# A change to a kernel

A Trainium2 kernel in raw Bass for eight cores. Each change is traced through the code before it is run; then its result is given, and at the end why.

## The inputs

The reference program's inputs, by name, type and shape, before any split over the cores:

~~~text
x: float32 [8, 512, 256]
ctx_1024: float32 [8, 1024, 256]
mask_BxSxS2_if1: int32 [8, 512, 1024]
L0_xattn_w_q: float32 [256, 256]
L0_xattn_b_q: float32 [256]
L0_xattn_w_k: float32 [256, 256]
L0_xattn_b_k: float32 [256]
L0_xattn_w_v: float32 [256, 256]
L0_xattn_b_v: float32 [256]
L0_xattn_w_o: float32 [256, 256]
L0_xattn_b_o: float32 [256]
L0_ffn_w_gate: float32 [704, 256]
L0_ffn_w_up: float32 [704, 256]
L0_ffn_w_down: float32 [256, 704]
~~~

## The kernel

This version passes the check below.

~~~python
import numpy as np
def build(nc, io):
    from concourse import mybir
    from contextlib import ExitStack
    f32, bf16, i32 = mybir.dt.float32, mybir.dt.bfloat16, mybir.dt.int32
    ALU, ACT, AX = mybir.AluOpType, mybir.ActivationFunctionType, mybir.AxisListType
    P = 128
    TT, D = io["x"].shape[1:]
    S = TT * P
    S2 = io["ctx"].shape[3] * 2
    H, DK = 16, 16
    KT = S2 // P
    DC = D // P
    HM = P // DK
    MT = H // HM
    PAR = 2
    GH = P // 32
    G = MT * PAR
    SETS = G * KT
    RING = 6
    NPROB = 3
    BLK = 16
    I = io["w_gate_up"].shape[1] // DC // 2
    IK = io["w_down"].shape[1] // D
    IW = [min(P, I - P * k) for k in range(IK)]
    CH = [256, 256, I - 512]
    HIDOFF = [0, 256, 512]
    GUOFF = [0, 512, 1024]
    CUT = 384
    PARTS = ((0, CUT), (CUT, I))
    EPS = 1e-5
    NEG = -1e9
    ROOM = 40.0
    SCALE = DK ** -0.5
    MAGIC = 1.5 * 2.0 ** 22
    QSTEPS = 9
    UNTIE = 1.0 - 2.0 ** -22
    WPIECE = 704
    NWP = DC * 2 * I // WPIECE
    DPIECE = IK * D // 2
    WARM = 11
    def gate_up(t):
        return [("gu", t, ch) for ch in range(len(CH))]
    def turned(t):
        return [("th", t, part) for part in range(2)]
    F_STEPS = [("op", 0), ("op", 1), ("op", 2), ("op", 3), ("tq", 0)] + gate_up(0) + [("tq", 1)] + gate_up(1) + turned(0) + \
        [("dn", 0), ("tq", 2)] + gate_up(2) + turned(1) + [("dn", 1), ("tq", 3)] + gate_up(3) + turned(2) + [("dn", 2)] + \
        turned(3) + [("dn", 3)]
    FI = {st: k for k, st in enumerate(F_STEPS)}
    GUS = [st for st in F_STEPS if st[0] == "gu"]
    BANKS = 8
    with ExitStack() as ctx:
        def sb(name, shape, dt=f32):
            return ctx.enter_context(nc.sbuf_tensor(name, shape, dt))
        def pb(name, shape, dt=f32):
            return ctx.enter_context(nc.psum_tensor(name, shape, dt))
        def sem(name):
            return ctx.enter_context(nc.semaphore(name))
        ident, ones8, ones = sb("ident", [P, P]), sb("ones8", [HM, P]), sb("ones", [P, 1])
        neghalf, warm = sb("neghalf", [P, 1]), sb("warm", [P, 512], bf16)
        primed = sb("primed", [P, 1])
        headsum, pm = sb("headsum", [P, HM], bf16), sb("pm", [P, PAR])
        bqk = sb("bqk", [P, 2 * MT])
        bv, bo = sb("bv", [P, D]), sb("bo", [P, D])
        wqT, wkT, wvT, woT = (sb(n, [P, DC, D]) for n in ("wqT", "wkT", "wvT", "woT"))
        wgu_raw, wguT = sb("wgu_raw", [P, DC * 2 * I]), sb("wguT", [P, DC, 2 * I])
        wd_raw, wdT = sb("wd_raw", [P, IK * D]), sb("wdT", [P, IK, D])
        xres, xn = sb("xres", [P, TT, D]), sb("xn", [P, TT, D])
        stat, mv, rstd = sb("stat", [P, TT, 6]), sb("mv", [P, TT, 2]), sb("rstd", [P, TT])
        xT, cT = sb("xT", [P, DC, S]), sb("cT", [P, 2, DC, 512])
        kT, qf = sb("kT", [P, MT, S2]), sb("qf", [P, MT, S])
        qz = sb("qz", [P, MT, PAR, S])
        ksq, qsq = sb("ksq", [P, MT, S2], bf16), sb("qsq", [P, MT, S], bf16)
        peak, bound, diag = sb("peak", [HM, MT, 3]), sb("bound", [HM, MT]), sb("diag", [HM, MT, HM])
        bsh = sb("bsh", [P, MT, HM])
        v_aug = sb("v_aug", [P, KT, H, DK + 1])
        prob = sb("prob", [P, NPROB, GH, S])
        oT, oden, oc = sb("oT", [P, S]), sb("oden", [P, S // 32]), sb("oc", [P, S])
        on = sb("on", [P, MT, S])
        mask_in, mins = sb("mask_in", [P, TT, S2], i32), sb("mins", [P, TT])
        flags, flagcol, flag_word = sb("flags", [P, 4]), sb("flagcol", [P, 1]), sb("flag_word", [1, 2], i32)
        g_mask, g_keep, g_prob, g_probT = (prob[:, k // 2, 2 * (k % 2):2 * (k % 2) + 2, :].rearrange("p a s -> p (a s)") for k in range(4))
        g_max, g_den = sb("g_max", [P, 2]), sb("g_den", [P, 2])
        g_v = mask_in[:, 0:2, :].rearrange("p t s -> p (t s)").bitcast(f32).rearrange("p (k e) -> p k e", k=KT)
        x2, y, xq = (sb(n, [P, TT, D]) for n in ("x2", "y", "xq"))
        hid, qm = sb("hid", [P, TT, I]), sb("qm", [P, 2, DPIECE])
        hqT, xqT = sb("hqT", [P, TT, IK, P]), sb("xqT", [P, TT, DC, P])
        stat2, mv2, negm = sb("stat2", [P, TT, 6]), sb("mv2", [P, TT, 2]), sb("negm", [P, TT])
        rstd2, rscale, rfac = sb("rstd2", [P, TT]), sb("rscale", [P, TT, 2]), sb("rfac", [P, 2])
        qsc, qrs = sb("qsc", [P, TT, (D + I) // BLK]), sb("qrs", [P, TT, (D + I) // BLK])
        wsc, wrs = (sb(n, [P, (DC * 2 * I + IK * D) // BLK]) for n in ("wsc", "wrs"))
        score = pb("score", [P, RING, S])
        o_ps, bankM = pb("o_ps", [P, S]), pb("bankM", [P, 512])
        def f_bank_of(k):
            u = k % BANKS
            return score[:, u, :] if u < RING else (o_ps, bankM)[u - RING][:]
        x_loaded = [sem(f"x_loaded{u}") for u in range(2)]
        ctx_loaded = [sem(f"ctx_loaded{u}") for u in range(2)]
        wk_loaded, wq_loaded, wv_loaded, wo_loaded, wd_loaded = (sem(f"w_{n}_loaded") for n in ("k", "q", "v", "o", "d"))
        bqk_loaded, bv_loaded, bo_loaded = (sem(f"b_{n}_loaded") for n in ("qk", "v", "o"))
        wgu_loaded = [sem(f"w_gu_loaded{u}") for u in range(2)]
        mask_loaded = [sem(f"mask_loaded{u}") for u in range(2)]
        id0, id_ready, head_cut, head_ready, neg_ready, vones_ready, o_zeroed, ones_ready, warm_ready, fac_ready = (
            sem(n) for n in ("id0", "id_ready", "head_cut", "head_ready", "neg_ready", "vones_ready", "o_zeroed",
                             "ones_ready", "warm_ready", "fac_ready"))
        mv_ready, eps_added, rstd_ready, xn_ready = (sem(n) for n in ("mv_ready", "eps_added", "rstd_ready", "xn_ready"))
        xt_filled, xt0_kept, xt1_kept = sem("xt_filled"), sem("xt0_kept"), sem("xt1_kept")
        k_filled, k_kept, k_squared = sem("k_filled"), sem("k_kept"), sem("k_squared")
        q_filled, q_kept, q_squared, qz_ready = (sem("q_" + n) for n in ("filled", "kept", "squared", "z_ready"))
        k1_filled, k1_kept, k1_squared = sem("k1_filled"), sem("k1_kept"), sem("k1_squared")
        n_filled, n_taken, diag_ready, b_filled, b_ready = (sem(n) for n in ("n_filled", "n_taken", "diag_ready", "b_filled", "b_ready"))
        v_filled, v_taken = sem("v_filled"), sem("v_taken")
        qk_done, exp_done, pv_done, o_free, o_norm = (sem(n) for n in ("qk_done", "exp_done", "pv_done", "o_free", "o_norm"))
        wgu_ready, wd_ready = sem("wgu_ready"), sem("wd_ready")
        flagcol_ready, fl_filled, flag_ready = (sem(n) for n in ("flagcol_ready", "fl_filled", "flag_ready"))
        g_loaded, g_score, g_free, g_shifted, g_exp, g_scaled, g_turned, g_copied, g_out, g_kept, dve_g = (
            sem("g_" + n) for n in ("loaded", "score", "free", "shifted", "exp", "scaled", "turned", "copied", "out", "kept", "dve"))
        f_filled, f_copied, f_taken, f_tanh, xres_ready, moments, mv2_ready, negm_ready, xc_ready = (
            sem(n) for n in ("f_filled", "f_copied", "f_taken", "f_tanh", "xres_ready", "moments", "mv2_ready", "negm_ready", "xc_ready"))
        eps2_added, rstd2_ready, rscale_ready, xq_ready, hq_ready = (
            sem(n) for n in ("eps2_added", "rstd2_ready", "rscale_ready", "xq_ready", "hq_ready"))
        y_stored, dve_chain, passed = sem("y_stored"), sem("dve_chain"), sem("passed")
        block = ctx.enter_context(nc.Block())
        def f_freed(eng, k):
            gu = F_STEPS[k][0] == "gu"
            eng.wait_ge(f_taken if gu else f_copied, sum((st[0] == "gu") == gu for st in F_STEPS[:k + 1]))
        def piece(k):
            if k < NWP:
                n, lo, raw, dst = WPIECE, k * WPIECE, wgu_raw, wguT[:].rearrange("p c n -> p (c n)")
                b = lo // BLK
            else:
                n, lo, raw, dst = DPIECE, (k - NWP) * DPIECE, wd_raw, wdT[:].rearrange("p k n -> p (k n)")
                b = (NWP * WPIECE + lo) // BLK
            return b, n // BLK, raw[:, lo:lo + n], dst[:, lo:lo + n]
        def blocks_of(ap):
            return ap.rearrange("p (k e) -> p k e", e=BLK)
        def each(ap):
            return ap.unsqueeze(2).to_broadcast([P, ap.shape[1], BLK])
        def stand(eng):
            eng.sem_inc(passed, 1)
        def alone(eng, s, value):
            eng.wait_ge(s, value)
            stand(eng)
        def flag_of(eng):
            alone(eng, flag_ready, 1)
            return eng.value_load(flag_word[0:1, 0:1], min_val=0, max_val=1)
        @block.sync
        def _(sp):
            def load(dst, src, s):
                sp.dma_start(dst, src).then_inc(s, 16)
            load(xres[:, 0:2, :], io["x"][:, 0:2, :], x_loaded[0])
            load(cT[:, 0], io["ctx"][:, 0], ctx_loaded[0])
            load(xres[:, 2:4, :], io["x"][:, 2:4, :], x_loaded[1])
            load(cT[:, 1], io["ctx"][:, 1], ctx_loaded[1])
            load(wvT[:], io["w_v"], wv_loaded)
            load(bv[:], io["b_v"].partition_broadcast(P), bv_loaded)
            for u in range(2):
                cols = slice(DC * I * u, DC * I * (u + 1))
                load(wgu_raw[:, cols], io["w_gate_up"][:, cols], wgu_loaded[u])
            load(bo[:], io["b_o"].partition_broadcast(P), bo_loaded)
            load(wd_raw[:], io["w_down"], wd_loaded)
            for u in range(2):
                load(mask_in[:, 2 * u:2 * u + 2, :], io["mask"][:, 2 * u:2 * u + 2, :], mask_loaded[u])
            load(woT[:], io["w_o"], wo_loaded)
            flag = flag_of(sp)
            with sp.If(flag > 0):
                alone(sp, o_norm, MT)
                for t in range(TT):
                    alone(sp, g_kept, H * t + 1)
                    load(g_mask.bitcast(i32), io["mask"][:, t, :], g_loaded)
                alone(sp, g_loaded, 16 * TT)
            out = io["out"].rearrange("(t p) d -> p t d", p=P)
            for t in range(TT):
                f_freed(sp, FI[("dn", t)])
                sp.dma_start(out[:, t, :], y[:, t, :]).then_inc(y_stored, 16)
            sp.wait_ge(y_stored, 16 * TT)
        @block.gpsimd
        def _(pool):
            nc.gpsimd.memset(ident[:], 0.0).then_inc(id0, 1)
            nc.gpsimd.memset(headsum[:], 1.0).then_inc(id0, 1)
            nc.gpsimd.memset(neghalf[:], -0.5).then_inc(neg_ready, 1)
            pool.wait_ge(id0, 2)
            nc.gpsimd.affine_select(out=ident[:], in_=ident[:], compare_op=ALU.not_equal, fill=1.0, base=0,
                                    pattern=[[-1, P]], channel_multiplier=1).then_inc(id_ready, 1)
            nc.gpsimd.affine_select(out=headsum[:], in_=headsum[:], compare_op=ALU.is_ge, fill=0.0,
                                    base=0, pattern=[[-DK, HM]], channel_multiplier=1).then_inc(head_cut, 1)
            pool.wait_ge(head_cut, 1)
            nc.gpsimd.affine_select(out=headsum[:], in_=headsum[:], compare_op=ALU.is_ge, fill=0.0,
                                    base=DK - 1, pattern=[[DK, HM]], channel_multiplier=-1).then_inc(head_ready, 1)
            nc.gpsimd.memset(rfac[:, 0:1], 1.0 / 6.0).then_inc(fac_ready, 1)
            nc.gpsimd.memset(rfac[:, 1:2], UNTIE).then_inc(fac_ready, 1)
            nc.gpsimd.memset(v_aug[:, :, :, DK:DK + 1], 1.0).then_inc(vones_ready, 1)
            def inv_std(var, out, added, ready, n):
                nc.gpsimd.tensor_scalar(out, var, EPS, None, ALU.add).then_inc(added, 1)
                pool.wait_ge(added, n + 1)
                nc.gpsimd.tensor_tensor(out, out, neghalf[:].to_broadcast([P, out.shape[1]]), ALU.pow).then_inc(ready, 1)
            pool.wait_ge(neg_ready, 1)
            for u in range(2):
                pool.wait_ge(mv_ready, u + 1)
                inv_std(mv[:, 2 * u:2 * u + 2, 1], rstd[:, 2 * u:2 * u + 2], eps_added, rstd_ready, u)
            pool.wait_ge(xn_ready, TT)
            pool.wait_ge(bo_loaded, 16)
            for t in range(TT):
                nc.gpsimd.tensor_tensor(xres[:, t, :], xres[:, t, :], bo[:], ALU.add).then_inc(xres_ready, 1)
            pool.wait_ge(fac_ready, 2)
            for t in range(TT):
                pool.wait_ge(mv2_ready, t + 1)
                inv_std(mv2[:, t, 1:2], rstd2[:, t:t + 1], eps2_added, rstd2_ready, t)
                pool.wait_ge(rstd2_ready, t + 1)
                nc.gpsimd.tensor_tensor(rscale[:, t, :], rfac[:], rstd2[:, t:t + 1].to_broadcast([P, 2]), ALU.mult).then_inc(rscale_ready, 1)
        @block.scalar
        def _(act):
            def load(dst, src, s):
                act.dma_start(dst, src).then_inc(s, 16)
            load(wkT[:], io["w_k"], wk_loaded)
            load(bqk[:], io["b_qk"], bqk_loaded)
            load(wqT[:], io["w_q"], wq_loaded)
            act.wait_ge(ones_ready, 1)
            nc.scalar.activation(primed[:], ones[:], ACT.Exp)
            def keep_k(half):
                act.wait_ge(k_filled, half + 1)
                if half == 0:
                    act.wait_ge(bqk_loaded, 16)
                nc.scalar.activation(kT[:, 0, 512 * half:512 * (half + 1)], score[:, 4 + half, :], ACT.Identity,
                                     bias=bqk[:, MT:MT + 1]).then_inc(k_kept, 1)
            def square_k(half):
                act.wait_ge(k_kept, half + 1)
                cols = slice(512 * half, 512 * (half + 1))
                nc.scalar.activation(ksq[:, 0, cols], kT[:, 0, cols], ACT.Square).then_inc(k_squared, 1)
            keep_k(0)
            act.wait_ge(xt_filled, 1)
            nc.scalar.copy(xT[:, 0, :], score[:, 0, :]).then_inc(xt0_kept, 1)
            square_k(0)
            keep_k(1)
            square_k(1)
            act.wait_ge(q_filled, 1)
            nc.scalar.activation(qf[:, 0, :], score[:, 2, :], ACT.Identity, bias=bqk[:, 0:1]).then_inc(q_kept, 1)
            act.wait_ge(q_kept, 1)
            nc.scalar.activation(qsq[:, 0, :], qf[:, 0, :], ACT.Square).then_inc(q_squared, 1)
            for s in range(GH * SETS):
                t, j = divmod(s, GH)
                m, par = divmod(t // KT, PAR)
                act.wait_ge(qk_done, s + 1)
                if s % (GH * KT * PAR) == 0:
                    act.wait_ge(b_ready, m + 1)
                if t >= NPROB:
                    act.wait_ge(pv_done, t - NPROB + 1)
                h = PAR * j + par
                nc.scalar.activation(prob[:, t % NPROB, j, :], score[:, s % RING, :], ACT.Exp, scale=SCALE,
                                     bias=bsh[:, m, h:h + 1]).then_inc(exp_done, 1)
            flag = flag_of(act)
            with act.If(flag > 0):
                for r in range(H * TT):
                    alone(act, g_shifted, r + 1)
                    nc.scalar.activation(g_prob, g_prob, ACT.Exp, bias=g_max[:, 1:2], scale=SCALE,
                                         accum_out=g_den[:, 0:1]).then_inc(g_exp, 1)
            for st in F_STEPS:
                k, kind, t = FI[st], st[0], st[1]
                bank = f_bank_of(k)
                act.wait_ge(f_filled, k + 1)
                if kind == "op":
                    act.wait_ge(moments, t + 1)
                    act.wait_ge(negm_ready, t + 1)
                    nc.scalar.activation(xq[:, t, :], bank[:, 0:D], ACT.Identity, bias=negm[:, t:t + 1]).then_inc(xc_ready, 1)
                    nc.scalar.copy(x2[:, t, :], bank[:, 0:D]).then_inc(f_copied, 1)
                elif kind == "dn":
                    nc.scalar.copy(y[:, t, :], bank[:, 0:D]).then_inc(f_copied, 1)
                elif kind == "tq":
                    nc.scalar.copy(xqT[:, t], bank[:, 0:D].rearrange("p (c s) -> p c s", c=DC)).then_inc(f_copied, 1)
                elif kind == "gu":
                    n, o = CH[st[2]], HIDOFF[st[2]]
                    nc.scalar.activation(hid[:, t, o:o + n], bank[:, 0:n], ACT.Tanh, scale=0.5).then_inc(f_tanh, 1)
                elif st[2] == 0:
                    nc.scalar.copy(hqT[:, t, 0:3, :].rearrange("p k t -> p (k t)"), bank[:, 0:3 * P]).then_inc(f_copied, 1)
                else:
                    nc.scalar.copy(hqT[:, t, 3:5, :].rearrange("p k t -> p (k t)"), bank[:, 0:2 * P])
                    nc.scalar.copy(hqT[0:IW[5], t, 5, :], bank[0:IW[5], 2 * P:3 * P]).then_inc(f_copied, 1)
        @block.vector
        def _(dve):
            count = [0]
            def link(ins):
                count[0] += 1
                ins.then_inc(dve_chain, 1)
                dve.wait_ge(dve_chain, count[0])
            def round_stage(k, v, sc, rs, m, pre):
                if k == 0:
                    return nc.vector.tensor_reduce(sc, blocks_of(v), AX.X, ALU.max, apply_absolute_value=True)
                if k == 1:
                    return nc.vector.tensor_scalar(sc, sc, pre[0], 1e-12, ALU.mult, ALU.max)
                if k == 2:
                    return nc.vector.reciprocal(rs, sc)
                if k == 3:
                    return nc.vector.scalar_tensor_tensor(blocks_of(v), blocks_of(v), pre[1], each(rs), ALU.mult, ALU.mult)
                if k == 4:
                    return nc.vector.tensor_scalar(m.bitcast(i32), v.bitcast(i32), 0x7F800000, None, ALU.bitwise_and)
                if k == 5:
                    return nc.vector.tensor_scalar(m, m, 1.0, MAGIC, ALU.max, ALU.mult)
                if k == 6:
                    return nc.vector.tensor_tensor(v, v, m, ALU.add)
                if k == 7:
                    return nc.vector.tensor_tensor(v, v, m, ALU.subtract)
                return nc.vector.tensor_tensor(blocks_of(v), blocks_of(v), each(sc), ALU.mult)
            def rounded(tiles, ready, lag=0):
                done = [0] * len(tiles)
                for step in range(QSTEPS + lag * (len(tiles) - 1)):
                    for i, (v, sc, rs, m, pre) in enumerate(tiles):
                        k = step - lag * i
                        if 0 <= k < QSTEPS:
                            if k > 0:
                                dve.wait_ge(dve_chain, done[i])
                            ins = round_stage(k, v, sc, rs, m, pre)
                            if k == QSTEPS - 1:
                                ins.then_inc(ready, 1)
                            else:
                                count[0] += 1
                                done[i] = count[0]
                                ins.then_inc(dve_chain, 1)
            def weight(ks):
                u = ks[0] // 2
                dve.wait_ge(wgu_loaded[u] if u < 2 else wd_loaded, 16)
                tiles = []
                for i, k in enumerate(ks):
                    b, nb, raw, _ = piece(k)
                    tiles.append((raw, wsc[:, b:b + nb], wrs[:, b:b + nb], qm[:, i, 0:raw.shape[1]], (1.0 / 6.0, UNTIE)))
                rounded(tiles, dve_chain)
                count[0] += len(ks)
                dve.wait_ge(dve_chain, count[0])
                for k in ks:
                    _, _, raw, dst = piece(k)
                    nc.vector.transpose(dst, raw).then_inc(wgu_ready if k < NWP else wd_ready, 1)
            def normalise(u):
                dve.wait_ge(x_loaded[u], 16)
                for t in (2 * u, 2 * u + 1):
                    ins = nc.vector.bn_stats(stat[:, t, :], xres[:, t, :])
                link(ins)
                for t in (2 * u, 2 * u + 1):
                    ins = nc.vector.bn_aggr(mv[:, t, :], stat[:, t, :])
                ins.then_inc(mv_ready, 1)
            def scaled(u):
                dve.wait_ge(mv_ready, u + 1)
                dve.wait_ge(rstd_ready, u + 1)
                for t in (2 * u, 2 * u + 1):
                    nc.vector.tensor_scalar(xn[:, t, :], xres[:, t, :], mv[:, t, 0:1], rstd[:, t:t + 1],
                                            ALU.subtract, ALU.mult).then_inc(xn_ready, 1)
            def peak_of(n, m, col, bank):
                dve.wait_ge(n_filled, n)
                nc.vector.tensor_reduce(peak[:, m, col:col + 1], bank[0:HM, :], AX.X, ALU.max).then_inc(n_taken, 1)
            def spread(m):
                dve.wait_ge(n_taken, 3 * (m + 1))
                link(nc.vector.scalar_tensor_tensor(bound[:, m:m + 1], peak[:, m, 0:1], peak[:, m, 1:2], peak[:, m, 2:3],
                                                    ALU.max, ALU.add))
                nc.vector.tensor_scalar(diag[:, m, :], ident[0:HM, 0:HM], bound[:, m:m + 1], -0.5 * SCALE,
                                        ALU.mult, ALU.mult).then_inc(diag_ready, 1)
            def shifts(m):
                dve.wait_ge(b_filled, m + 1)
                nc.vector.tensor_copy(bsh[:, m, :], bankM[:, 0:HM]).then_inc(b_ready, 1)
            def parity(m):
                for par in range(PAR):
                    nc.vector.tensor_scalar(qz[:, m, par, :], qf[:, m, :], pm[:, par:par + 1], None, ALU.mult).then_inc(qz_ready, 1)
            def keep_v(kt):
                if kt == 0:
                    dve.wait_ge(bv_loaded, 16)
                    dve.wait_ge(vones_ready, 1)
                dve.wait_ge(v_filled, kt + 1)
                bank = score[:, 4 + kt, 0:D] if kt < 2 else bankM[:, 0:D]
                nc.vector.tensor_tensor(v_aug[:, kt, :, 0:DK], bank.rearrange("p (h e) -> p h e", e=DK),
                                        bv[:].rearrange("p (h e) -> p h e", e=DK), ALU.add).then_inc(v_taken, 1)
            def keep_k1(n):
                dve.wait_ge(k1_filled, n + 1)
                dst, sq = (kT[:, 1, 512 * n:512 * (n + 1)], ksq[:, 1, 512 * n:512 * (n + 1)]) if n < 2 else (qf[:, 1, :], qsq[:, 1, :])
                b = MT + 1 if n < 2 else 1
                nc.vector.tensor_scalar(dst, bankM[:], bqk[:, b:b + 1], None, ALU.add).then_inc(k1_kept, 1)
                dve.wait_ge(k1_kept, n + 1)
                nc.vector.tensor_tensor(sq, dst, dst, ALU.mult).then_inc(k1_squared, 1)
            def look(u):
                dve.wait_ge(mask_loaded[u], 16)
                for t in (2 * u, 2 * u + 1):
                    ins = nc.vector.tensor_reduce(mins[:, t:t + 1], mask_in[:, t, :], AX.X, ALU.min)
                link(ins)
            def flag_inputs():
                link(nc.vector.tensor_reduce(flags[:, 0:1], mins[:], AX.X, ALU.min))
                dve.wait_ge(b_ready, MT)
                link(nc.vector.tensor_reduce(flags[:, 1:2], bsh[:].rearrange("p m e -> p (m e)"), AX.X, ALU.min))
                link(nc.vector.tensor_scalar(flags[:, 2:3], flags[:, 0:1], 1.0, None, ALU.is_ge))
                link(nc.vector.tensor_scalar(flags[:, 3:4], flags[:, 1:2], -ROOM, None, ALU.is_ge))
                link(nc.vector.tensor_tensor(flagcol[:], flags[:, 2:3], flags[:, 3:4], ALU.mult))
                nc.vector.tensor_scalar(flagcol[:], flagcol[:], -1.0, 1.0, ALU.mult, ALU.add).then_inc(flagcol_ready, 1)
            def flag_out():
                dve.wait_ge(fl_filled, 1)
                link(nc.vector.tensor_scalar(flag_word[:, 0:1], bankM[0:1, 0:1], 0.5, None, ALU.is_gt))
                nc.vector.tensor_copy(flag_word[:, 1:2], flag_word[:, 0:1]).then_inc(flag_ready, 1)
            def o_step(g, q0=0, q1=S):
                m, par = divmod(g, PAR)
                dve.wait_ge(pv_done, KT * (g + 1))
                t1, t2 = (o[:, q0:q1].rearrange("p (c r) -> p c r", r=32) for o in (oT, oc))
                den = oden[:, q0 // 32:q1 // 32]
                turn = nc.vector.transpose(oT[:, q0:q1], o_ps[:, q0:q1])
                link(turn)
                if q1 == S:
                    dve.sem_inc(o_free, 1)
                link(nc.vector.reciprocal(den.unsqueeze(2), t1[:, :, DK:DK + 1]))
                link(nc.vector.tensor_tensor(t2[:, :, DK * par:DK * (par + 1)], t1[:, :, 0:DK],
                                             den.unsqueeze(2).to_broadcast([P, (q1 - q0) // 32, DK]), ALU.mult))
                if par == 1:
                    nc.vector.transpose(on[:, m, q0:q1], oc[:, q0:q1]).then_inc(o_norm, 1)
            def general(dve_flag):
                with dve.If(dve_flag > 0):
                    done = [0]
                    def chain(ins):
                        done[0] += 1
                        ins.then_inc(dve_g, 1)
                        alone(dve, dve_g, done[0])
                    alone(dve, o_norm, MT + 1)
                    chain(nc.vector.tensor_copy(g_v.rearrange("p k (h e) -> p k h e", e=DK), v_aug[:, :, :, 0:DK]))
                    for t in range(TT):
                        alone(dve, g_loaded, 16 * (t + 1))
                        chain(nc.vector.tensor_scalar(g_keep, g_mask.bitcast(i32), 0, None, ALU.not_equal))
                        neg = -NEG / SCALE
                        chain(nc.vector.tensor_scalar(g_mask, g_keep, neg, -neg, ALU.mult, ALU.add))
                        for h in range(H):
                            r, m, j, par = t * H + h, h // HM, h % HM // PAR, h % PAR
                            alone(dve, g_score, r + 1)
                            nc.vector.tensor_tensor(g_prob[:, 0:512], score[:, 0, :], g_keep[:, 0:512], ALU.mult)
                            nc.vector.tensor_tensor(g_prob[:, 512:S2], score[:, 1, :], g_keep[:, 512:S2], ALU.mult).then_inc(g_free, 1)
                            alone(dve, g_free, r + 1)
                            chain(nc.vector.tensor_tensor(g_prob, g_prob, g_mask, ALU.add))
                            chain(nc.vector.tensor_reduce(g_max[:, 0:1], g_prob, AX.X, ALU.max))
                            nc.vector.tensor_scalar(g_max[:, 1:2], g_max[:, 0:1], -SCALE, None, ALU.mult).then_inc(g_shifted, 1)
                            alone(dve, g_exp, r + 1)
                            chain(nc.vector.reciprocal(g_den[:, 1:2], g_den[:, 0:1]))
                            nc.vector.tensor_scalar(g_prob, g_prob, g_den[:, 1:2], None, ALU.mult).then_inc(g_scaled, 1)
                            alone(dve, g_turned, r + 1)
                            nc.vector.tensor_copy(g_probT[:, 0:512], score[:, 0, :])
                            nc.vector.tensor_copy(g_probT[:, 512:S2], score[:, 1, :]).then_inc(g_copied, 1)
                            alone(dve, g_out, r + 1)
                            rows, cols = slice(32 * j, 32 * j + 32), slice(t * P, (t + 1) * P)
                            if par == 0:
                                ins = nc.vector.tensor_scalar(on[rows, m, cols], score[rows, 2, 0:P], pm[rows, 0:1], None, ALU.mult)
                            else:
                                ins = nc.vector.scalar_tensor_tensor(on[rows, m, cols], score[rows, 2, 0:P], pm[rows, 1:2], on[rows, m, cols],
                                                                     ALU.mult, ALU.add)
                            ins.then_inc(g_kept, 1)
                            alone(dve, g_kept, r + 2)
                    dve.sem_inc(o_norm, 1)
            def project(t):
                k = FI[("op", t)]
                dve.wait_ge(f_filled, k + 1)
                nc.vector.bn_stats(stat2[:, t, :], f_bank_of(k)[:, 0:D]).then_inc(moments, 1)
                dve.wait_ge(moments, t + 1)
                nc.vector.bn_aggr(mv2[:, t, :], stat2[:, t, :]).then_inc(mv2_ready, 1)
                dve.wait_ge(mv2_ready, t + 1)
                nc.vector.tensor_scalar(negm[:, t:t + 1], mv2[:, t, 0:1], -1.0, None, ALU.mult).then_inc(negm_ready, 1)
            def inputs(ts, lag=0):
                nb = D // BLK
                tiles = []
                for i, t in enumerate(ts):
                    dve.wait_ge(xc_ready, t + 1)
                    dve.wait_ge(rscale_ready, t + 1)
                    tiles.append((xq[:, t, :], qsc[:, t, 0:nb], qrs[:, t, 0:nb], qm[:, i, 0:D], (rscale[:, t, 0:1], rscale[:, t, 1:2])))
                rounded(tiles, xq_ready, lag)
            def hidden(t, ch):
                k = FI[("gu", t, ch)]
                n, o = CH[ch], HIDOFF[ch]
                hg, bank = hid[:, t, o:o + n], f_bank_of(k)
                dve.wait_ge(f_tanh, GUS.index(("gu", t, ch)) + 1)
                link(nc.vector.scalar_tensor_tensor(hg, hg, 1.0, bank[:, 0:n], ALU.add, ALU.mult))
                nc.vector.scalar_tensor_tensor(hg, hg, 0.5, bank[:, n:2 * n], ALU.mult, ALU.mult).then_inc(f_taken, 1)
            def hidden_quantised(t):
                f_freed(dve, FI[("gu", t, 2)])
                b0 = D // BLK
                tiles = []
                for lo, hi in PARTS:
                    bs = slice(b0 + lo // BLK, b0 + hi // BLK)
                    tiles.append((hid[:, t, lo:hi], qsc[:, t, bs], qrs[:, t, bs], qm[:, t % 2, lo:hi], (1.0 / 6.0, UNTIE)))
                rounded(tiles, hq_ready)
            nc.vector.memset(warm[:], 0.0).then_inc(warm_ready, 1)
            nc.vector.memset(ones[:], 1.0).then_inc(ones_ready, 1)
            nc.vector.memset(ones8[:], 1.0).then_inc(ones_ready, 1)
            nc.vector.memset(o_ps[:], 0.0).then_inc(o_zeroed, 1)
            dve.sem_inc(g_kept, 1)
            dve.wait_ge(head_ready, 1)
            nc.vector.tensor_reduce(pm[:], headsum[:].rearrange("p (a b) -> p b a", b=PAR), AX.X, ALU.add)
            normalise(0)
            normalise(1)
            scaled(0)
            scaled(1)
            dve.wait_ge(xt_filled, 2)
            nc.vector.tensor_copy(xT[:, 1, :], score[:, 1, :]).then_inc(xt1_kept, 1)
            peak_of(1, 0, 0, bankM)
            dve.wait_ge(q_kept, 1)
            parity(0)
            peak_of(2, 0, 1, score[:, 3, :])
            peak_of(3, 0, 2, bankM)
            spread(0)
            keep_v(0)
            shifts(0)
            keep_v(1)
            keep_v(2)
            keep_v(3)
            keep_v(4)
            keep_v(5)
            keep_v(6)
            keep_v(7)
            weight((0, 1))
            o_step(0)
            keep_k1(0)
            weight((2, 3))
            keep_k1(1)
            keep_k1(2)
            dve.wait_ge(k1_kept, 3)
            parity(1)
            for n, col in ((4, 0), (5, 1), (6, 2)):
                peak_of(n, 1, col, bankM)
            spread(1)
            shifts(1)
            o_step(1)
            look(0)
            look(1)
            flag_inputs()
            flag_out()
            weight((4, 5))
            o_step(2)
            for q0 in range(0, S, 256):
                o_step(3, q0, q0 + 256)
            general(flag_of(dve))
            for t in range(TT):
                project(t)
            inputs((0, 1), 2)
            inputs((2, 3), 2)
            for t in range(TT):
                for ch in range(len(CH)):
                    hidden(t, ch)
                hidden_quantised(t)
        @block.tensor
        def _(pe):
            def mm(out, lhsT, rhs, start=True, stop=True):
                return nc.tensor.matmul(out, lhsT, rhs, start=start, stop=stop)
            def project_k(bank, m, half):
                for c in range(DC):
                    ins = mm(bank, wkT[:, c, m * P:(m + 1) * P], cT[:, half, c, :], c == 0, c == DC - 1)
                return ins
            def project_q(bank, m):
                for c in range(DC):
                    ins = mm(bank, wqT[:, c, m * P:(m + 1) * P], xT[:, c, :], c == 0, c == DC - 1)
                return ins
            def project_v(kt):
                if kt < 2:
                    pe.wait_ge(k_kept, kt + 1)
                elif kt == 2:
                    pe.wait_ge(b_ready, 1)
                else:
                    pe.wait_ge(v_taken, kt)
                if kt == 0:
                    pe.wait_ge(wv_loaded, 16)
                bank = score[:, 4 + kt, 0:D] if kt < 2 else bankM[:, 0:D]
                for c in range(DC):
                    ins = mm(bank, cT[:, kt // 4, c, kt % 4 * P:(kt % 4 + 1) * P], wvT[:, c, :], c == 0, c == DC - 1)
                ins.then_inc(v_filled, 1)
            def norms(bank, squares):
                mm(bank[0:HM, :], headsum[:], squares).then_inc(n_filled, 1)
            def qk(t):
                g, kt = divmod(t, KT)
                m, par = divmod(g, PAR)
                if t == 0:
                    pe.wait_ge(k_kept, 1)
                    pe.wait_ge(xt0_kept, 1)
                    pe.wait_ge(xt1_kept, 1)
                    pe.wait_ge(n_taken, 2)
                if t == 1:
                    pe.wait_ge(v_taken, 2)
                if t == 4:
                    pe.wait_ge(k_kept, 2)
                if kt == 0:
                    pe.wait_ge(qz_ready, 2 * m + par + 1)
                    if m == 1:
                        pe.wait_ge(k1_kept, 2)
                for j in range(GH):
                    rows = slice(32 * j, 32 * j + 32)
                    if GH * t + j >= RING:
                        pe.wait_ge(exp_done, GH * t + j - RING + 1)
                    mm(score[:, (GH * t + j) % RING, :], kT[rows, m, kt * P:(kt + 1) * P], qz[rows, m, par, :]).then_inc(qk_done, 1)
            def pv(t):
                g, kt = divmod(t, KT)
                m, par = divmod(g, PAR)
                if t == 0:
                    pe.wait_ge(o_zeroed, 1)
                if g == 0:
                    pe.wait_ge(v_taken, kt + 1)
                elif kt == 0:
                    pe.wait_ge(o_free, g)
                pe.wait_ge(exp_done, GH * (t + 1))
                for j in range(GH):
                    ins = mm(o_ps[32 * j:32 * j + DK + 1, :], v_aug[:, kt, HM * m + PAR * j + par, :], prob[:, t % NPROB, j, :],
                             kt == 0, kt == KT - 1)
                ins.then_inc(pv_done, 1)
            def f_step(st):
                k, kind, t = FI[st], st[0], st[1]
                bank = f_bank_of(k)
                if k >= BANKS:
                    f_freed(pe, k - BANKS)
                elif k == 0:
                    pe.wait_ge(exp_done, GH * SETS)
                elif k == RING:
                    pe.wait_ge(o_free, G)
                    pe.wait_ge(flag_ready, 1)
                if kind == "op":
                    pe.wait_ge(xres_ready, t + 1)
                    mm(bank[:, 0:D], ident[:], xres[:, t, :], True, False)
                    pe.wait_ge(wo_loaded, 16)
                    pe.wait_ge(o_norm, 2 + t // 2)
                    for j in range(DC):
                        ins = mm(bank[:, 0:D], on[:, j, t * P:(t + 1) * P], woT[:, j, :], False, j == DC - 1)
                elif kind == "tq":
                    pe.wait_ge(xq_ready, t + 1)
                    for j in range(DC):
                        ins = nc.tensor.transpose(bank[:, j * P:(j + 1) * P], xq[:, t, j * P:(j + 1) * P], ident[:])
                elif kind == "gu":
                    n, o = CH[st[2]], GUOFF[st[2]]
                    pe.wait_ge(wgu_ready, NWP)
                    f_freed(pe, FI[("tq", t)])
                    for j in range(DC):
                        ins = mm(bank[:, 0:2 * n], xqT[:, t, j, :], wguT[:, j, o:o + 2 * n], j == 0, j == DC - 1)
                elif kind == "th":
                    pe.wait_ge(hq_ready, 2 * t + st[2] + 1)
                    for i, j in enumerate(range(3 * st[2], 3 * st[2] + 3)):
                        ins = nc.tensor.transpose(bank[0:IW[j], i * P:(i + 1) * P], hid[:, t, j * P:j * P + IW[j]], ident[:])
                else:
                    f_freed(pe, FI[("op", t)])
                    mm(bank[:, 0:D], ident[:], x2[:, t, :], True, False)
                    pe.wait_ge(wd_ready, 2)
                    f_freed(pe, FI[("th", t, 0)])
                    for j in range(IK):
                        if j == 3:
                            f_freed(pe, FI[("th", t, 1)])
                        ins = mm(bank[:, 0:D], hqT[0:IW[j], t, j, :], wdT[0:IW[j], j, :], False, j == IK - 1)
                ins.then_inc(f_filled, 1)
            def general(flag):
                with pe.If(flag > 0):
                    alone(pe, exp_done, GH * SETS)
                    alone(pe, o_norm, MT + 1)
                    for t in range(TT):
                        for h in range(H):
                            r, m, j, par = t * H + h, h // HM, h % HM // PAR, h % PAR
                            rows = slice(32 * j, 32 * j + 32)
                            alone(pe, g_kept, r + 1)
                            for u in range(2):
                                ins = mm(score[:, u, :], qz[rows, m, par, t * P:(t + 1) * P], kT[rows, m, u * 512:(u + 1) * 512])
                            ins.then_inc(g_score, 1)
                            alone(pe, g_scaled, r + 1)
                            for k in range(KT):
                                ins = nc.tensor.transpose(score[:, k // 4, (k % 4) * P:(k % 4 + 1) * P], g_prob[:, k * P:(k + 1) * P], ident[:])
                            ins.then_inc(g_turned, 1)
                            alone(pe, g_copied, r + 1)
                            for k in range(KT):
                                ins = mm(score[rows, 2, 0:P], g_v[:, k, P * m + 32 * j:P * m + 32 * j + 32],
                                         g_probT[:, k * P:(k + 1) * P], k == 0, k == KT - 1)
                            ins.then_inc(g_out, 1)
                    alone(pe, g_kept, H * TT + 1)
            pe.wait_ge(warm_ready, 1)
            for _ in range(WARM):
                mm(bankM[:], warm[:, 0:P], warm[:])
            pe.wait_ge(wk_loaded, 16)
            pe.wait_ge(ctx_loaded[0], 16)
            project_k(score[:, 4, :], 0, 0).then_inc(k_filled, 1)
            pe.wait_ge(id_ready, 1)
            for c in range(DC):
                for t in range(TT):
                    pe.wait_ge(xn_ready, t + 1)
                    ins = nc.tensor.transpose(score[:, c, t * P:(t + 1) * P], xn[:, t, c * P:(c + 1) * P], ident[:])
                ins.then_inc(xt_filled, 1)
            pe.wait_ge(ctx_loaded[1], 16)
            project_k(score[:, 5, :], 0, 1).then_inc(k_filled, 1)
            pe.wait_ge(head_ready, 1)
            pe.wait_ge(k_squared, 1)
            norms(bankM, ksq[:, 0, 0:512])
            pe.wait_ge(wq_loaded, 16)
            pe.wait_ge(xt0_kept, 1)
            pe.wait_ge(xt1_kept, 1)
            project_q(score[:, 2, :], 0).then_inc(q_filled, 1)
            project_v(0)
            pe.wait_ge(k_squared, 2)
            norms(score[:, 3, :], ksq[:, 0, 512:S2])
            pe.wait_ge(q_squared, 1)
            pe.wait_ge(n_taken, 1)
            norms(bankM, qsq[:, 0, :])
            for t in range(SETS + 1):
                if t < SETS:
                    qk(t)
                if t == 0:
                    pe.wait_ge(ones_ready, 2)
                    pe.wait_ge(diag_ready, 1)
                    mm(bankM[:, 0:HM], ones8[:], diag[:, 0, :]).then_inc(b_filled, 1)
                    project_v(1)
                elif t < KT - 1:
                    project_v(t + 1)
                elif t in (KT, KT + 2):
                    if t == KT:
                        pe.wait_ge(v_taken, KT)
                    else:
                        pe.wait_ge(k1_kept, 1)
                    project_k(bankM[:], 1, (t - KT) // 2).then_inc(k1_filled, 1)
                elif t == KT + 3:
                    pe.wait_ge(k1_kept, 2)
                    project_q(bankM[:], 1).then_inc(k1_filled, 1)
                elif t in (KT + 4, KT + 5):
                    n = t - KT - 4
                    if n == 0:
                        pe.wait_ge(k1_kept, 3)
                    else:
                        pe.wait_ge(n_taken, 4)
                    pe.wait_ge(k1_squared, n + 1)
                    norms(bankM, ksq[:, 1, 512 * n:512 * (n + 1)])
                elif t == KT + 6:
                    pe.wait_ge(n_taken, 5)
                    pe.wait_ge(k1_squared, 3)
                    norms(bankM, qsq[:, 1, :])
                elif t == KT + 7:
                    pe.wait_ge(diag_ready, 2)
                    mm(bankM[:, 0:HM], ones8[:], diag[:, 1, :]).then_inc(b_filled, 1)
                elif t == 3 * KT - 2:
                    pe.wait_ge(flagcol_ready, 1)
                    mm(bankM[0:1, 0:1], flagcol[:], ones[:]).then_inc(fl_filled, 1)
                if t >= 1:
                    pv(t - 1)
            general(flag_of(pe))
            for st in F_STEPS:
                f_step(st)
def blocks(w):
    n, k = w.shape
    return np.ascontiguousarray(w.reshape(n // 32, 32, k // 128, 4, 32).transpose(3, 1, 2, 0, 4)).reshape(128, -1)
def chunked(w):
    k, n = w.shape
    return np.ascontiguousarray(w.reshape(k // 128, 128, n).transpose(1, 0, 2))
def laid_out(i):
    gate, up, down = (np.asarray(i["L0_ffn_w_" + n]) for n in ("gate", "up", "down"))
    cuts = [(lo, min(lo + 256, gate.shape[0])) for lo in range(0, gate.shape[0], 256)]
    gate_up = np.concatenate([w[lo:hi] for lo, hi in cuts for w in (gate, up)])
    filled = np.zeros((down.shape[0], -(-down.shape[1] // 128) * 128), down.dtype)
    filled[:, :down.shape[1]] = down
    shared = {"w_gate_up": blocks(gate_up), "w_down": blocks(filled)}
    for n in "qkvo":
        shared[f"w_{n}"] = chunked(np.asarray(i[f"L0_xattn_w_{n}"]).T)
    shared["b_qk"] = np.ascontiguousarray(np.concatenate([np.asarray(i[f"L0_xattn_b_{n}"]).reshape(-1, 128) for n in "qk"]).T)
    for n in "vo":
        shared[f"b_{n}"] = np.ascontiguousarray(i[f"L0_xattn_b_{n}"])
    per_core = []
    for c in range(i["x"].shape[0]):
        ctx = chunked(np.asarray(i["ctx_1024"][c]).T)
        per_core.append(dict(
            shared, x=chunked(np.asarray(i["x"][c])),
            ctx=np.ascontiguousarray(ctx.reshape(128, ctx.shape[1], 2, -1).transpose(0, 2, 1, 3)),
            mask=chunked(np.asarray(i["mask_BxSxS2_if1"][c]))))
    return per_core
def kernel(**inputs):
    import concourse.bacc as bacc
    from concourse import mybir
    from concourse.bass_utils import run_bass_kernel_spmd as run
    per_core = laid_out(inputs)
    nc = bacc.Bacc("TRN2", target_bir_lowering=False, num_devices=1)
    io = {name: nc.dram_tensor(name, a.shape, mybir.dt.from_np(a.dtype), kind="ExternalInput").ap()
          for name, a in per_core[0].items()}
    io["out"] = nc.dram_tensor("out", np.asarray(inputs["x"]).shape[1:], mybir.dt.float32, kind="ExternalOutput").ap()
    build(nc, io)
    r = run(nc, per_core, core_ids=list(range(len(per_core))))
    return np.stack([r.results[c]["out"] for c in range(len(per_core))])
~~~

## The check

Each version is built for the chip and then run in the instruction-level simulator with its race detector on. The run must end, and the outputs must be finite and agree with the reference within bounds. A version can fail by a data race, a semaphore race, a deadlock, NaN or inf, wrong values, a read of memory that it has not written, or a refusal by the build. The simulator fills memory that was never written with NaN and refuses most reads of bytes that still belong to an earlier tile. The race detector takes semaphore waits and drains, with what follows from them, as order. Queue order serves between TensorE's matmuls and transposes, except in the row-tile case below; on another engine it does not order a compute instruction's write after an earlier compute instruction's read, whatever the distance. It also counts as data races, when nothing orders them, two engines on one PSUM bank and 32-partition quadrant, reads included; two matmuls from different row tiles of one tiling mode into one bank and quadrant; and two Pool instructions in which different Q7 cores both read or both write the same 16 partitions, the cores being counted from each operand's start partition. A wait on an engine's compute instruction covers its earlier compute instructions. Most reads of SBUF or PSUM bytes last written under another tensor's name are refused, padding included.

## Change 1, to the kernel above

~~~diff
--- before.py
+++ after.py
@@ -72,7 +72,7 @@
         qz = sb("qz", [P, MT, PAR, S])
         ksq, qsq = sb("ksq", [P, MT, S2], bf16), sb("qsq", [P, MT, S], bf16)
         peak, bound, diag = sb("peak", [HM, MT, 3]), sb("bound", [HM, MT]), sb("diag", [HM, MT, HM])
-        bsh = sb("bsh", [P, MT, HM])
+        bsh = sb("bsh", [P, MT, 4])
         v_aug = sb("v_aug", [P, KT, H, DK + 1])
         prob = sb("prob", [P, NPROB, GH, S])
         oT, oden, oc = sb("oT", [P, S]), sb("oden", [P, S // 32]), sb("oc", [P, S])
@@ -237,17 +237,17 @@
             nc.scalar.activation(qf[:, 0, :], score[:, 2, :], ACT.Identity, bias=bqk[:, 0:1]).then_inc(q_kept, 1)
             act.wait_ge(q_kept, 1)
             nc.scalar.activation(qsq[:, 0, :], qf[:, 0, :], ACT.Square).then_inc(q_squared, 1)
-            for s in range(GH * SETS):
-                t, j = divmod(s, GH)
+            for s in range(2 * SETS):
+                t, p = divmod(s, 2)
                 m, par = divmod(t // KT, PAR)
-                act.wait_ge(qk_done, s + 1)
-                if s % (GH * KT * PAR) == 0:
+                act.wait_ge(qk_done, t + 1)
+                if s % (2 * KT * PAR) == 0:
                     act.wait_ge(b_ready, m + 1)
                 if t >= NPROB:
                     act.wait_ge(pv_done, t - NPROB + 1)
-                h = PAR * j + par
-                nc.scalar.activation(prob[:, t % NPROB, j, :], score[:, s % RING, :], ACT.Exp, scale=SCALE,
-                                     bias=bsh[:, m, h:h + 1]).then_inc(exp_done, 1)
+                u = 2 * (s % (RING // 2))
+                nc.scalar.activation(prob[:, t % NPROB, 2 * p:2 * p + 2, :], score[:, u:u + 2, :], ACT.Exp, scale=SCALE,
+                                     bias=bsh[:, m, 2 * p + par:2 * p + par + 1]).then_inc(exp_done, 1)
             flag = flag_of(act)
             with act.If(flag > 0):
                 for r in range(H * TT):
@@ -278,6 +278,7 @@
         @block.vector
         def _(dve):
             count = [0]
+            rounded_to = [0] * (NWP + 2)
             def link(ins):
                 count[0] += 1
                 ins.then_inc(dve_chain, 1)
@@ -315,19 +316,21 @@
                                 count[0] += 1
                                 done[i] = count[0]
                                 ins.then_inc(dve_chain, 1)
-            def weight(ks):
-                u = ks[0] // 2
-                dve.wait_ge(wgu_loaded[u] if u < 2 else wd_loaded, 16)
-                tiles = []
-                for i, k in enumerate(ks):
-                    b, nb, raw, _ = piece(k)
-                    tiles.append((raw, wsc[:, b:b + nb], wrs[:, b:b + nb], qm[:, i, 0:raw.shape[1]], (1.0 / 6.0, UNTIE)))
-                rounded(tiles, dve_chain)
-                count[0] += len(ks)
-                dve.wait_ge(dve_chain, count[0])
-                for k in ks:
-                    _, _, raw, dst = piece(k)
-                    nc.vector.transpose(dst, raw).then_inc(wgu_ready if k < NWP else wd_ready, 1)
+            def weight(ks, first, end):
+                for step in range(first, end):
+                    for k in ks:
+                        b, nb, raw, dst = piece(k)
+                        if step == 0:
+                            dve.wait_ge(wgu_loaded[k // 2] if k < NWP else wd_loaded, 16)
+                        else:
+                            dve.wait_ge(dve_chain, rounded_to[k])
+                        if step == QSTEPS:
+                            nc.vector.transpose(dst, raw).then_inc(wgu_ready if k < NWP else wd_ready, 1)
+                        else:
+                            count[0] += 1
+                            rounded_to[k] = count[0]
+                            round_stage(step, raw, wsc[:, b:b + nb], wrs[:, b:b + nb], qm[:, k % 2, 0:raw.shape[1]],
+                                        (1.0 / 6.0, UNTIE)).then_inc(dve_chain, 1)
             def normalise(u):
                 dve.wait_ge(x_loaded[u], 16)
                 for t in (2 * u, 2 * u + 1):
@@ -353,7 +356,8 @@
                                         ALU.mult, ALU.mult).then_inc(diag_ready, 1)
             def shifts(m):
                 dve.wait_ge(b_filled, m + 1)
-                nc.vector.tensor_copy(bsh[:, m, :], bankM[:, 0:HM]).then_inc(b_ready, 1)
+                src = bankM[:, 0:HM].rearrange("p (pp jj par) -> p pp par jj", pp=2, jj=2)
+                nc.vector.tensor_reduce(bsh[:, m, :].rearrange("p (pp par) -> p pp par", pp=2), src, AX.X, ALU.min).then_inc(b_ready, 1)
             def parity(m):
                 for par in range(PAR):
                     nc.vector.tensor_scalar(qz[:, m, par, :], qf[:, m, :], pm[:, par:par + 1], None, ALU.mult).then_inc(qz_ready, 1)
@@ -501,25 +505,33 @@
             keep_v(5)
             keep_v(6)
             keep_v(7)
-            weight((0, 1))
+            weight((0, 1), 0, 2)
+            keep_k1(0)
+            weight((0, 1), 2, 3)
             o_step(0)
-            keep_k1(0)
-            weight((2, 3))
+            weight((0, 1), 3, 4)
             keep_k1(1)
             keep_k1(2)
             dve.wait_ge(k1_kept, 3)
             parity(1)
-            for n, col in ((4, 0), (5, 1), (6, 2)):
-                peak_of(n, 1, col, bankM)
+            peak_of(4, 1, 0, bankM)
+            weight((0, 1), 4, 5)
+            peak_of(5, 1, 1, bankM)
+            weight((0, 1), 5, 6)
+            peak_of(6, 1, 2, bankM)
             spread(1)
             shifts(1)
+            weight((0, 1), 6, 8)
             o_step(1)
+            weight((0, 1), 8, 10)
+            weight((2, 3), 0, 5)
+            o_step(2)
+            weight((2, 3), 5, 10)
             look(0)
             look(1)
             flag_inputs()
             flag_out()
-            weight((4, 5))
-            o_step(2)
+            weight((4, 5), 0, 10)
             for q0 in range(0, S, 256):
                 o_step(3, q0, q0 + 256)
             general(flag_of(dve))
@@ -566,6 +578,8 @@
                     pe.wait_ge(xt0_kept, 1)
                     pe.wait_ge(xt1_kept, 1)
                     pe.wait_ge(n_taken, 2)
+                else:
+                    pe.wait_ge(exp_done, 2 * t - 1)
                 if t == 1:
                     pe.wait_ge(v_taken, 2)
                 if t == 4:
@@ -576,9 +590,8 @@
                         pe.wait_ge(k1_kept, 2)
                 for j in range(GH):
                     rows = slice(32 * j, 32 * j + 32)
-                    if GH * t + j >= RING:
-                        pe.wait_ge(exp_done, GH * t + j - RING + 1)
-                    mm(score[:, (GH * t + j) % RING, :], kT[rows, m, kt * P:(kt + 1) * P], qz[rows, m, par, :]).then_inc(qk_done, 1)
+                    ins = mm(score[:, (GH * t + j) % RING, :], kT[rows, m, kt * P:(kt + 1) * P], qz[rows, m, par, :])
+                ins.then_inc(qk_done, 1)
             def pv(t):
                 g, kt = divmod(t, KT)
                 m, par = divmod(g, PAR)
@@ -588,7 +601,7 @@
                     pe.wait_ge(v_taken, kt + 1)
                 elif kt == 0:
                     pe.wait_ge(o_free, g)
-                pe.wait_ge(exp_done, GH * (t + 1))
+                pe.wait_ge(exp_done, 2 * t + 2)
                 for j in range(GH):
                     ins = mm(o_ps[32 * j:32 * j + DK + 1, :], v_aug[:, kt, HM * m + PAR * j + par, :], prob[:, t % NPROB, j, :],
                              kt == 0, kt == KT - 1)
@@ -599,7 +612,7 @@
                 if k >= BANKS:
                     f_freed(pe, k - BANKS)
                 elif k == 0:
-                    pe.wait_ge(exp_done, GH * SETS)
+                    pe.wait_ge(exp_done, 2 * SETS)
                 elif k == RING:
                     pe.wait_ge(o_free, G)
                     pe.wait_ge(flag_ready, 1)
@@ -636,7 +649,7 @@
                 ins.then_inc(f_filled, 1)
             def general(flag):
                 with pe.If(flag > 0):
-                    alone(pe, exp_done, GH * SETS)
+                    alone(pe, exp_done, 2 * SETS)
                     alone(pe, o_norm, MT + 1)
                     for t in range(TT):
                         for h in range(H):
~~~

### Trace

1. Hunks in order.
- `bsh` shrinks to `[P, MT, 4]`.
- ACT's exp loop: 2·SETS trips, two PSUM banks per ACTIVATE, `qk_done` per tile, `exp_done` per pair, one bias column per pair and parity.
- `rounded_to` is added, and `weight(ks, first, end)` becomes resumable; it touches `wsc`, `wrs`, `qm`, `wgu_raw`/`wd_raw` and `dve_chain`.
- `shifts` becomes a min reduction of `bankM[:, 0:HM]` into `bsh`.
- The DVE main sequence is reordered: weight pieces are spread out, `keep_k1(0)` precedes `o_step(0)`, and `o_step(2)` moves.
- `qk`: one wait `exp_done >= 2t-1`, one increment per tile.
- `pv`, `f_step` and PE's `general`: `exp_done` thresholds rescaled.

2. Constants. `ctx` gives S2 = 1024, so KT = 8. H = DK = 16 gives HM = 8, MT = 2, G = 4, SETS = 32, GH = 4. Four pieces of 704 fit I = 704, so NWP = 4, `rounded_to` has 6 entries and pieces 4 and 5 are `w_down`.

3. Do the score slots agree? `qk(t)` writes `(4t+j) % 6`: t=0 gives 0,1,2,3; t=1 gives 4,5,0,1; t=2 gives 2,3,4,5. ACT reads `u = 2 * (s % 3)`: s=0,1 gives 0 and 2; s=2,3 gives 4 and 0; s=4,5 gives 2 and 4. They agree, and by period 3 they agree through t=31.

4. Is slot reuse guarded? Tile t uses pairs 2t and 2t+1, which replace pairs 2t-3 and 2t-2. Those are finished at `exp_done` = 2t-1, which is the wait. For t=1 the value is 1 (banks 0,1 freed), and banks 4,5 are covered by `v_taken` 2. For t=31 it is 61. Each reused bank passes through that wait, so a different row tile writing it later is also ordered.

5. Is `exp_done >= 1` at t=1 circular? Exp s=0 needs `qk_done` 1 and `b_ready` 1. PE issues `qk(0)` and then the `b_filled` matmul in trip t=0, before `qk(1)`. DVE's `shifts(0)` follows `keep_v(0)`, whose `project_v(0)` is earlier still. Not circular.

6. Is the two-bank ACTIVATE legal? The input is `[P, 2, 512]` fp32 from PSUM, 1024 elements, and the output is SBUF fp32 of the same shape. The Trainium skill's advanced-details page says trn2 allows several PSUM banks to be read with one instruction. The wait `qk_done >= t+1` covers all four matmuls of the tile, since the increment sits on the last. `prob` slot reuse still waits `pv_done >= t-2`. `pv(t)` waits 2t+2, exactly both pairs. The final value is 64 = 2·SETS in `f_step` and `general`.

7. Does the bias match? Head index is h = 2j+par with j = 2pp+jj, so h = 4pp+2jj+par, the order `(pp jj par)`. The reduction leaves column 2pp+par, which is what ACT reads as `2 * p + par`. The min takes the more negative shift, so exponents stay at or below zero and the denominator cancels the change. `flags` tests the min over all of `bsh`, the same number as before. `b_ready` is waited at s=0 and s=32 (t=16, m=1). Values hold.

8. Resumable `weight`: each stage waits `rounded_to[k]`, set to the running `dve_chain` count at the preceding stage of that piece; `link` shares the same count, so numbering stays consistent. Step 9 waits for step 8 and transposes. Loads: pieces 0,1 wait `wgu_loaded[0]`, 2,3 `wgu_loaded[1]`, 4,5 `wd_loaded`. Does `qm[:, k % 2]` get overwritten too soon? Piece 2 writes it at step 4, while piece 0 last reads it at step 7, and step 8 of piece 0 waited for that. Closed for 4,5 likewise. `oc`: `o_step(1)` ends with an unwaited transpose reading `oc`, but steps 8 and 9 of pieces 0,1 follow and step 9 waits on later increments, so `o_step(2)` may overwrite it.

9. Early DVE order against PE. `keep_k1(0)` waits `k1_filled` 1, produced at t=8 (`t == KT`) after `v_taken` 8, before `pv(7)`. `o_step(0)` then waits `pv_done` 8, produced by that `pv(7)`. PE's `pv(8)` at t=9 waits `o_free` 1, given by `o_step(0)`. At t=10 PE waits `k1_kept` 1, already given. `keep_k1(1)` and `keep_k1(2)` meet t=10 and t=11; the three peaks meet t=12, 13 and 14; `spread(1)` and `shifts(1)` meet t=15. `o_step(1)` waits `pv_done` 16, from `pv(15)` at t=16, whose `qk(16)` needs `qz_ready` 3 from `parity(1)`, already issued. All progresses.

10. Late DVE order. The new text reads `o_step(1)`, `weight((0, 1), 8, 10)`, `weight((2, 3), 0, 5)`, `o_step(2)`, `weight((2, 3), 5, 10)`, `look(0)`, `look(1)`, `flag_inputs()`, `flag_out()`. `o_step(2)` begins with `dve.wait_ge(pv_done, KT * (g + 1))`, so 24. Can PE reach 24 before DVE issues `flag_inputs`?
PE's unchanged branch is `elif t == 3 * KT - 2:` with `pe.wait_ge(flagcol_ready, 1)`. That is t = 22, and no earlier branch of the chain takes 22: they stop at KT+7 = 15. Within trip 22 the order is `qk(22)`, this wait, then `pv(21)`. Completed before it are `pv(0)` to `pv(20)`, so `pv_done` is at most 21.
`flagcol_ready` has a single increment, the last instruction of `flag_inputs()`, which DVE reaches only after `o_step(2)`.

11. Does anything else break the cycle? `pv_done` is incremented only in `pv`, on PE, behind the stalled wait in program order. `flagcol_ready` is incremented by no other engine. The wait at t=22 is outside any `If`. ACT then stops as well: after `qk(22)` it finishes s=45 and waits `qk_done` 24. SP, ACT and PE later need `flag_ready`, which comes after `flag_inputs`. In the earlier order `flag_inputs` came right after `o_step(1)` (needing 16), so the cycle is new. DVE waits for 24 while PE holds at 21, on every schedule.

12. Could something fail earlier? The bank checks in steps 3 to 6, the buffer reuse in step 8 and the waits in step 9 close. The new reduction has one PSUM input, a `[P,2,2,2]` source and a `[P,2,2]` SBUF output; no listed rule forbids it. Every byte of `bsh[:, m]` is written before `b_ready`.

13. Forecast: the exp pairing, shared shift and split rounding hold. The moved `o_step(2)` puts DVE's wait for `pv_done` 24 ahead of the only increment of `flagcol_ready`, which PE needs at t=22 to pass 21. This is certain on every schedule, so the run should stop in a deadlock.

Verdict before the run: it deadlocks (chance of passing: 2 in 100).

### Result

The version deadlocked.

~~~text
DeadlockException: Deadlock detected!
simulate(): machine quiescent with 53 timeline(s) still parked — deadlock:
  core 0 I-137: parked on SemWait { wait: SyncWait { sync_type: semaphore, id: 177, ant_name: Some("mv2_ready"), wait_mode: sem_ge_imm, wait_value: Some(1), wait_reg: None }, receive_overhead_ns: 35 }
  core 0 I-317: parked on SemWait { wait: SyncWait { sync_type: semaphore, id: 150, ant_name: Some("qk_done"), wait_mode: sem_ge_imm, wait_value: Some(24), wait_reg: None }, receive_overhead_ns: 4 }
  core 0 I-3407: parked on SemWait { wait: SyncWait { sync_type: semaphore, id: 157, ant_name: Some("flagcol_ready"), wait_mode: sem_ge_imm, wait_value: Some(1), wait_reg: None }, receive_overhead_ns: 29 }
[cut]
~~~

## Trying a fix

Steps 10 and 11 found it: the message's `flagcol_ready` wait for 1 is PE's at t = 22, and its `qk_done` wait for 24 is ACT's. The flag matmul must follow `pv(23)`, so from trip 25; moving it to trip 30 keeps the new DVE order.

~~~diff
--- before.py
+++ after.py
@@ -731,5 +731,5 @@
                     pe.wait_ge(diag_ready, 2)
                     mm(bankM[:, 0:HM], ones8[:], diag[:, 1, :]).then_inc(b_filled, 1)
-                elif t == 3 * KT - 2:
+                elif t == 4 * KT - 2:
                     pe.wait_ge(flagcol_ready, 1)
                     mm(bankM[0:1, 0:1], flagcol[:], ones[:]).then_inc(fl_filled, 1)
~~~

At trip 30 PE has issued `pv(28)`, so `pv_done` 24 and `o_step(2)` need nothing from the flag, and `pv(24)` gets `o_free` 3. `flag_out` precedes `o_step(3)`, which waits for `pv_done` 32; PE reaches it once `flagcol_ready` arrives. `bankM` has no user between trips 15 and 30, and `flag_ready` is first needed after the loop. The remaining risk is a race or wrong value in the late sections that the deadlock hid; the recount finds none. Chance of passing: 93 in 100.

The patched version passed the check.

The run confirms that trip 30 ends the cycle with the DVE order kept; nothing was run on a chip. The patch cures the fault and takes back nothing of the change. It gives up an overlap: `flag_out()` now holds DVE until PE's trip 30, so `weight((4, 5), 0, 10)` cannot start beside the earlier trips. Moving `o_step(2)` behind `flag_out()` would also break the cycle, but no run tested that.

## Why change 1 failed

The deciding rule comes from the code: each engine's waits stand in program order, so two engines stop for good when each waits for a count that the other gives only behind its own wait. In the kernel before, `flag_inputs()` came ahead of `o_step(2)` and needed no more than `pv_done` 16, which PE gives well before trip 22. A chip would hang as well, since the semaphores can never be satisfied.

The trace in hindsight. Steps 10 and 11 decided it, and both hold on the cycle. Step 11 is loose in one place: in the earlier order `look(0)` and `look(1)` stood between `o_step(1)` and `flag_inputs()`. Neither waits for `pv_done`, so the cycle is not affected.

The score slots, `exp_done` thresholds, bias columns and split `weight` are borne out in the simulator by the patched version, which keeps them. The two-bank ACTIVATE was not run on a chip.

To carry over. When a step that waits on one engine's progress is moved ahead of the producer of a flag, find the trip at which that engine waits for the flag, and compare the count it has given by then with the count the moved step needs.
